# A change to a kernel

A Trainium2 kernel in raw Bass. Each change is traced through the code before it is run; then its result is given, and at the end why.

## The inputs

From the reference program:

~~~python
kernel_name = 'mk_hybrid_d1_jaxref_r8_733ad4'
~~~

The reference program's inputs, by name, type and shape:

~~~text
L0_attn_a_hidden_states: float32 [4, 1024, 128]
L0_attn_a_qkv_w: float32 [384, 128]
L0_attn_a_q_norm_w: float32 [128]
L0_attn_a_k_norm_w: float32 [128]
L0_attn_a_lr_proj_w: float32 [12, 128]
L0_attn_a_lr_proj_b: float32 [12]
L0_attn_a_w0: float32 [4, 64, 32]
L0_attn_a_w1: float32 [4, 32, 64]
L0_attn_a_w2: float32 [4, 64, 32]
L0_attn_b_Wq: float32 [128, 128]
L0_attn_b_bq: float32 [128]
L0_attn_b_Wk: float32 [128, 128]
L0_attn_b_bk: float32 [128]
L0_attn_b_Wv: float32 [128, 128]
L0_attn_b_bv: float32 [128]
L0_attn_b_Wo: float32 [128, 128]
L0_attn_b_bo: float32 [128]
L0_ffn_gate_w: float32 [8, 128]
L0_ffn_gate_proj_w: float32 [8, 256, 128]
L0_ffn_up_proj_w: float32 [8, 256, 128]
L0_ffn_down_proj_w: float32 [8, 128, 256]
~~~

## The kernel

This version passes the check below. Parts that the changes do not touch are left out, as marked.

~~~python
import concourse.bass as bass
from concourse import mybir
import math
from contextlib import ExitStack
F32, F32R, BF16, I32 = mybir.dt.float32, mybir.dt.float32r, mybir.dt.bfloat16, mybir.dt.int32
ALU = mybir.AluOpType
ACT = mybir.ActivationFunctionType
AX = mybir.AxisListType
P = 128
BATCH, SEQ, D = 4, 1024, 128
TOKENS = BATCH * SEQ
LN_EPS = 1e-5
EXPERTS = 8
CAPACITY = int(1.25 * TOKENS / EXPERTS)
GROUP = 512
BUFFERS = 2
TILES = SEQ // P
HEADS, HS = 16, 8
ROT = HS // 2
# ... lines 20 to 23 left out
CHUNKS = SEQ // CHUNK
# ... lines 25 to 28 left out
def fast_weight_inputs(nc, x_in, tok_out, t_out, w_in, lr_bias, norm_w, consts):
    ctx = ExitStack()
    with ctx:
        sb = lambda n, shape, dt=F32: ctx.enter_context(nc.sbuf_tensor(f"prep_{n}", shape, dt))
        ps = lambda n, shape: ctx.enter_context(nc.psum_tensor(f"prep_{n}", shape, F32))
        sem = lambda n: ctx.enter_context(nc.semaphore(f"prep_{n}"))
# ... lines 35 to 38 left out
        ident = sb("ident", [P, P])
        negh = sb("negh", [P, TILES * 2])
        xb = sb("xb", [P, TILES, D])
        stats = sb("stats", [P, TILES, 6])
        mv = sb("mv", [P, TILES, 2])
        vareps = sb("vareps", [P, TILES])
        rstd = sb("rstd", [P, TILES])
        xn = sb("xn", [P, TILES, D])
# ... lines 47 to 67 left out
        tok = sb("tok", [P, CHUNKS, 2, 3 * D])
# ... lines 69 to 72 left out
        x_loaded, tok_stored, t_stored = sem("x_loaded"), sem("tok_stored"), sem("t_stored")
        stats_done, rstd_done, xn_done, xt_psum, xt_done = sem("stats_done"), sem("rstd_done"), sem("xn_done"), sem("xt_psum"), sem("xt_done")
# ... lines 75 to 83 left out
        def batches(engine, body):
            with engine.Fori(0, BATCH // 2 - 1) as i:
                body(i * 2, 0, 2)
                body(i * 2 + 1, 1, 2)
            body(BATCH - 2, 0, 1)
            body(BATCH - 1, 1, 0)
        @block.sync
        def _(sp):
# ... lines 92 to 96 left out
            def batch(b, s, left):
# ... lines 98 to 107 left out
        def _(pool):
# ... lines 109 to 115 left out
            def batch(b, s, left):
# ... lines 117 to 135 left out
        def _(act):
            def load(b):
                wait(act, xn_done, b)
                act.dma_start(xb[:], x_in[bass.ds(b, 1)].rearrange("a (j p) d -> p (a j) d", p=P)).then_inc(x_loaded, 16)
# ... lines 140 to 146 left out
            def batch(b, s, left):
# ... lines 148 to 176 left out
        def _(pe):
# ... lines 178 to 190 left out
            def batch(b, s, left):
# ... lines 192 to 204 left out
        def _(dve):
# ... lines 206 to 213 left out
            def normalize(b, after_transposes=True):
                dve.wait_ge(rstd_done, b + 1)
                if after_transposes:
                    dve.wait_ge(xt_psum, b)
                for j in range(TILES):
                    last = nc.vector.tensor_scalar(xn[:, j], xb[:, j], mv[:, j, 0:1], rstd[:, j:j + 1], ALU.subtract, ALU.mult)
                last.then_inc(xn_done, 1)
            def batch(b, s, left):
# ... lines 222 to 282 left out
def fast_weight_stage(nc, x_in, x_out, tok_in, t_in, w_start, consts, expert):
    H, HID, DH = FW_HEADS, FW_HID, FW_D
    ctx = ExitStack()
    with ctx:
        sb = lambda n, shape, dt=F32: ctx.enter_context(nc.sbuf_tensor(f"fw_{n}", shape, dt))
        sem = lambda n: ctx.enter_context(nc.semaphore(f"fw_{n}"))
        ident = sb("ident", [P, P])
# ... lines 290 to 294 left out
        tok = sb("tok", [P, 2 * BATCH, 3 * D])
# ... lines 296 to 322 left out
        weights_in, setup, waits_passed = sem("weights_in"), sem("setup"), sem("waits_passed")
        tok_in_s, kv_in_s, q_in_s, x_in_s, x_stored = sem("tok_loaded"), sem("kv_loaded"), sem("q_loaded"), sem("x_loaded"), sem("x_stored")
        norm_sq, norm_root, state_done, turned = sem("norm_sq"), sem("norm_root"), sem("state_done"), sem("turned")
        wb_act, wb_dve = sem("wb_act"), sem("wb_dve")
        kv_psum, tanh_done, sg_done, v_done, dgate_done, back_dve, back_pool = (sem(n) for n in ("kv_psum", "tanh_done", "sg_done", "v_done", "dgate_done", "back_dve", "back_pool"))
        dw_psum, rs_done, fro_psum, fro_done, root_done, start_done = (sem(n) for n in ("dw_psum", "rs_done", "fro_psum", "fro_done", "root_done", "start_done"))
        a_psum, a_done, aa_psum, m_done, xy_psum, xy_done = (sem(n) for n in ("a_psum", "a_done", "aa_psum", "m_done", "xy_psum", "xy_done"))
        q_psum, qth_done, prod_done, o_psum, o_done = (sem(n) for n in ("q_psum", "qth_done", "prod_done", "o_psum", "o_done"))
# ... lines 331 to 334 left out
        zeros_set = sem("zeros_set")
# ... lines 336 to 345 left out
        def _(sp):
# ... lines 347 to 350 left out
            def load_tok(c):
                sp.dma_start(tok[:], tok_in[bass.ds(c, 1)].rearrange("a p b n -> (a p) b n")).then_inc(tok_in_s, 16)
            def load_kv(c):
                sp.dma_start(Tkv[:], t_in[bass.ds(c, 1)].rearrange("a p b k n -> (a p) b k n")[:, :, 1:3]).then_inc(kv_in_s, 16)
            def load_q(c):
                sp.dma_start(Tq[:], t_in[bass.ds(c, 1)].rearrange("a p b k n -> (a p) b k n")[:, :, 0]).then_inc(q_in_s, 16)
            def load_x(c):
                for b in range(BATCH):
                    sp.dma_start(xc[:, 2 * b:2 * b + 2], x_in[b].rearrange("(c j p) d -> c p j d", c=CHUNKS, p=P)[bass.ds(c, 1)].rearrange("a p j d -> (a p) j d")).then_inc(x_in_s, 16)
            def store_x(c):
                wait(sp, o_done, 1 + (c + 1) * BATCH)
                for b in range(BATCH):
                    sp.dma_start(x_out[b].rearrange("(c j p) d -> c p j d", c=CHUNKS, p=P)[bass.ds(c, 1)].rearrange("a p j d -> (a p) j d"), xo[:, 2 * b:2 * b + 2]).then_inc(x_stored, 16)
# ... lines 364 to 368 left out
            for dst, src in expert["loads"]:
                sp.dma_start(dst[:], src).then_inc(expert["loaded"], 16)
# ... lines 371 to 377 stand in the diff
                wait(sp, dw_psum, c + 1)
                load_kv(c + 1)
# ... lines 380 to 384 left out
        def root_of_squares(norms):
            nc.gpsimd.tensor_tensor(norms[:], ssq[:], half[:], ALU.pow).then_inc(norm_root, 1)
        @block.gpsimd
        def _(pool):
# ... lines 389 to 393 left out
            with pool.Fori(0, CHUNKS - 1) as c:
# ... lines 395 to 404 left out
                nc.gpsimd.tensor_tensor(froot[:], fro[:], half[:, 0:12], ALU.pow).then_inc(root_done, 1)
# ... lines 406 to 415 left out
        def _(act):
            act.wait_ge(setup, SETUP)
            act.wait_ge(weights_in, 3 * 16)
            def distribute(c):
# ... lines 420 to 422 left out
                act.wait_ge(turned, c + 1)
# ... lines 424 to 428 left out
            def query_tanh(c, b):
                act.wait_ge(q_psum, c * BATCH + b + 1)
                nc.scalar.activation(qth[:], banks[:, 6], ACT.Tanh, scale=0.5).then_inc(qth_done, 1)
            with act.Fori(0, CHUNKS - 1) as c:
                distribute(c)
                for b in range(BATCH):
# ... lines 435 to 441 left out
                    nc.scalar.activation(hb[s][:], gate_up[:, :, 256:512], ACT.Copy).then_inc(tanh_done, 1)
# ... lines 443 to 565 left out
        def _(dve):
# ... lines 567 to 600 left out
            def polynomial(it, step, g):
                dve.wait_ge(aa_psum, step + g + 1)
                nc.vector.scalar_tensor_tensor(M[g][:], banks[:, g].rearrange("p (b n) -> p b n", b=BATCH), NEWTON[it][2], T1[g][:],
                                               ALU.mult, ALU.add).then_inc(m_done, 1)
# ... lines 605 to 608 left out
            with dve.Fori(0, CHUNKS - 1) as c:
                distribute(c)
                for b in range(BATCH):
# ... lines 612 to 618 left out
                    nc.vector.scalar_tensor_tensor(v[s][:], gba, 1.0, sg[s][:], ALU.add, ALU.subtract).then_inc(v_done, 1)
# ... lines 620 to 674 left out
                add_output(CHUNKS - 1, b)
LISTS = 2 * EXPERTS
# ... lines 677 to 684 stand in the diff
    parts = {n: sb(n, F32R) for n in ("wg_hi", "wg_lo", "wu_hi", "wu_lo")}
    wg, wu = (sb(n, of=whole) for n in ("wg", "wu"))
    return {
        **parts, "wd": wd[:].rearrange("p e (k d) -> p e k d", k=2),
        "split": ((wg, (parts["wg_hi"], parts["wg_lo"])), (wu, (parts["wu_hi"], parts["wu_lo"]))),
        "loads": ((wg, gate_proj), (wu, up_proj), (wd, down_proj.rearrange("p e k d -> p e (k d)"))),
# ... lines 691 to 701 stand in the diff
        ps = lambda n, shape: ctx.enter_context(nc.psum_tensor(f"{name}_{n}", shape, F32))
        sems = []
        def sem(n):
            sems.append(nc.alloc_semaphore(name=f"{name}_{n}"))
            return sems[-1]
        wg_hi, wg_lo, wu_hi, wu_lo, wd = (weights[n] for n in ("wg_hi", "wg_lo", "wu_hi", "wu_lo", "wd"))
        wr = sb("wr", [P, EXPERTS])
        ident = sb("ident", [P, P])
        tri_f = sb("tri_f", [P, P])
        tri = sb("tri", [P, P], BF16)
# ... lines 712 to 726 stand in the diff
        rstd = sb("rstd", [P, quarters, tiles])
        xT = [sb(f"xT{s}", [P, 2, 512]) for s in range(2)]
# ... lines 729 to 735 left out
        top = sb("top", [P, 2, tiles])
        chosen = sb("chosen", [P, tiles + 1, 2, EXPERTS], BF16)
        wsum = sb("wsum", [P, tiles])
        rank = sb("rank", [P, tiles, 2, EXPERTS])
        carry = sb("carry", [P, 2, EXPERTS])
        within = sb("within", [P, tiles, 2, EXPERTS])
# ... lines 742 to 755 stand in the diff
        ps_y = [ps(f"ps_y{s}", [P, 4, D]) for s in range(2)]
        logits = [ps_g[s][:, 0:tiles * EXPERTS].rearrange("p (j e) -> p j e", e=EXPERTS) for s in range(2)]
        counts_all = [ps_u[s][:, 0:(tiles + 1) * 2 * EXPERTS].rearrange("p (j k e) -> p j k e", k=2, e=EXPERTS) for s in range(2)]
        weights_in, x_loaded = sem("weights_in"), [sem(f"x_loaded{b}") for b in range(quarters)]
        setup, iotas, tri_cast = sem("setup"), sem("iotas"), sem("tri_cast")
        stats_done, rstd_done, xn_done, xt_psum, xt_done = sem("stats_done"), sem("rstd_done"), sem("xn_done"), sem("xt_psum"), sem("xt_done")
# ... lines 762 to 805 stand in the diff
                pool.wait_ge(stats_done, b + 1)
                pool.drain()
                nc.gpsimd.tensor_scalar(vareps[:], mv[:, b, :, 1], LN_EPS, None, ALU.add)
                pool.drain()
                nc.gpsimd.tensor_tensor(rstd[:, b], vareps[:], negh[:], ALU.pow).then_inc(rstd_done, 1)
            for b in range(quarters):
                rsqrt(b)
            pool.wait_ge(weights["cleared"], len(weights["to_clear"]) * 16)
            for k in range(2):
                for b in range(quarters):
# ... lines 816 to 835 stand in the diff
            nc.scalar.activation(tri[:], tri_f[:], ACT.Copy).then_inc(tri_cast, 1)
            def copy_xt(b):
                for h in range(2):
# ... lines 839 to 841 left out
                    nc.scalar.activation(xT[b % 2][:, h], ps_t[h][:], ACT.Copy).then_inc(xt_done, 1)
            copy_xt(0)
            for b in range(quarters):
                act.wait_ge(lsub_done, b + 1)
                nc.scalar.activation(prob[:], lsub[:], ACT.Exp).then_inc(exp_done, 1)
                if b + 1 < quarters:
                    copy_xt(b + 1)
            def hi(n):
                first, end = BLOCKS[n % PER]
                size = P * (end - first)
                act.wait_ge(t_psum, n + 1)
# ... lines 853 to 868 stand in the diff
                size = P * (end - first)
                for k in range(2):
                    act.wait_ge(gu_done, 2 * n + k + 1)
                    if n >= 1:
                        act.wait_ge(hid_done, 2 * (n - 1) + k + 1)
                    nc.scalar.activation(gated[k][:, 0:size], ps_g[k][:, 0:size], ACT.Silu).then_inc(silu_done, 1)
# ... lines 875 to 882 stand in the diff
            pe.wait_ge(setup, SETUP)
            def transposes(b):
                pe.wait_ge(xn_done, b + 1)
                for h in range(2):
# ... lines 887 to 893 stand in the diff
                if b >= 2:
                    pe.wait_ge(lsub_done, b - 1)
# ... lines 896 to 911 left out
            for b in range(quarters):
                if b + 1 < quarters:
                    transposes(b + 1)
                    router(b + 1)
                ranks(b)
            def turn(n):
                i, (first, end) = n // PER, BLOCKS[n % PER]
                if first == 0:
                    pe.wait_ge(xs_loaded[i % RING], (i // RING + 1) * 16)
# ... lines 921 to 928 stand in the diff
                size, half = P * (end - first), slice(k * P, (k + 1) * P)
                if k == 0:
# ... lines 931 to 933 left out
                for out, w_hi, w_lo in ((ps_g[k], wg_hi, wg_lo), (ps_u[k], wu_hi, wu_lo)):
                    nc.tensor.matmul(out[:, 0:size], w_hi[:, e, half], xT_hi[n % 2][:, 0:size], start=True, stop=False)
# ... lines 936 to 938 left out
            def down(n):
                e, (first, end) = n // PER % EXPERTS, BLOCKS[n % PER]
                pe.wait_ge(hid_done, 2 * n + 2)
                if n >= 2:
                    pe.wait_ge(y_done, n - 1)
# ... lines 944 to 947 left out
            pe.wait_ge(ranks_read, quarters)
# ... lines 949 to 958 left out
        def _(dve):
            def statistics(b):
                dve.drain()
                dve.wait_ge(x_loaded[b], 16)
                for j in range(tiles):
                    nc.vector.bn_stats(stats[:, j], xb[:, b * tiles + j])
                dve.drain()
                for j in range(tiles):
                    last = nc.vector.bn_aggr(mv[:, b, j], stats[:, j])
                last.then_inc(stats_done, 1)
            def normalize(b):
# ... lines 970 to 976 stand in the diff
            def probabilities(b):
                dve.wait_ge(logits_done, b + 1)
                nc.vector.reduce_max(lmax[:], logits[b % 2], AX.X)
                dve.drain()
                nc.vector.tensor_tensor(lsub[:], logits[b % 2], row(lmax[:]), ALU.subtract).then_inc(lsub_done, 1)
# ... lines 982 to 1008 left out
            def shares():
                nc.vector.tensor_tensor(wsum[:], top[:, 0], top[:, 1], ALU.add)
                dve.drain()
                nc.vector.tensor_scalar(wsum[:], wsum[:], 1e-9, None, ALU.add)
                dve.drain()
                nc.vector.reciprocal(wsum[:], wsum[:])
# ... lines 1015 to 1022 stand in the diff
                dve.drain()
                nc.vector.tensor_tensor(carry[:], carry[:], total, ALU.add).then_inc(ranks_read, 1)
                nc.vector.scalar_tensor_tensor(within[:], rank[:], float(CAPACITY), chosen[:, 0:tiles], ALU.is_le, ALU.mult)
                nc.vector.tensor_tensor(rank[:], rank[:], base[:].unsqueeze(1).broadcast_to([P, tiles, 2, EXPERTS]), ALU.add)
                dve.drain()
                nc.vector.reduce_sum(kept[:], within[:], AX.X)
                nc.vector.tensor_tensor(rank[:], rank[:], chosen[:, 0:tiles], ALU.mult)
# ... lines 1030 to 1046 stand in the diff
            statistics(1)
            statistics(2)
            statistics(3)
            dve.wait_ge(weights_in, 4 * 16)
            for b in range(quarters):
                probabilities(b)
                if b + 1 < quarters:
                    normalize(b + 1)
                normalize_probabilities(b)
# ... lines 1056 to 1074 stand in the diff
                size = P * (end - first)
                for k in range(2):
                    if k == 1 and n + 1 < blocks:
                        lo(n + 1)
                    dve.wait_ge(silu_done, 2 * n + k + 1)
# ... lines 1080 to 1087 stand in the diff
    ctx = ExitStack()
    with ctx:
        sb = lambda n, shape, dt=F32: ctx.enter_context(nc.sbuf_tensor(f"att_{n}", shape, dt))
        ps = lambda n, shape: ctx.enter_context(nc.psum_tensor(f"att_{n}", shape, F32))
        sem = lambda n: ctx.enter_context(nc.semaphore(f"att_{n}"))
# ... lines 1093 to 1096 left out
        ident = sb("ident", [P, P])
# ... lines 1098 to 1101 left out
        negh = sb("negh", [P, TILES])
        xb = sb("xb", [P, TILES, D])
        res = sb("res", [P, TILES, D])
        stats = sb("stats", [P, TILES, 6])
        mv = sb("mv", [P, TILES, 2])
        vareps = sb("vareps", [P, TILES])
        rstd = sb("rstd", [P, TILES])
        xn = sb("xn", [P, TILES, D])
        xT = sb("xT", [P, SEQ])
        qkv = sb("qkv", [P, TILES, 3 * D])
        JH = TILES * HEADS
        turned = [sb(f"turned{k}", [P, JH, ROT]) for k in range(2)]
# ... lines 1114 to 1129 left out
        yT = sb("yT", [P, SEQ])
        ps1 = [ps(f"ps1{s}", [P, 512]) for s in range(2)]
        ps2 = [ps(f"ps2{s}", [P, 2, 512]) for s in range(2)]
        pso = ps("pso", [P, 512])
        psm = ps("psm", [P, 512])
# ... lines 1135 to 1141 stand in the diff
        s2_done, exp_done, pv_done, o_copied, out_done = sem("s2_done"), sem("exp_done"), sem("pv_done"), sem("o_copied"), sem("out_done")
        QUADS = HEADS // QUAD
        MAX_STEPS = [(j, c) for j in range(TILES) for c in range(1 + (j >= 4))]
        EXP_STEPS = [(c, i) for c in range(2) for i in range(4 * c + 4)]
        STEPS = len(MAX_STEPS)
# ... lines 1147 to 1153 stand in the diff
        class Slot:
            def __init__(self, b, t, start, first=False, prep=False, output=False, last=False):
                self.b, self.t, self.G, self.start, self.first, self.prep, self.output = b, t, b * QUADS + t, start, first, prep, output
                self.more1, self.more2 = not (last and t == QUADS - 1), not (last and t >= QUADS - 2)
                places = {**COMMON, **(PREP if prep else {}), **(VALUES if t == QUADS - 1 and not last else {}), **(OUTPUT if output else {})}
                absent = (["o1"] if first else []) + ([] if self.more2 else ["k", "q1"]) + ([] if self.more1 else ["q2"])
                self.uses = {place: places[place] for place in sorted(places, key=IN_ORDER) if places[place] not in absent}
# ... lines 1161 to 1170 left out
        def batch_slots(b, last=False, body=None):
            slots = []
# ... lines 1173 to 1189 left out
        def _(sp):
            for count in (misc_free, o_copied):
                sp.sem_inc(count, 1)
            batch = lambda x, b: x[bass.ds(b, 1)].rearrange("a (j p) d -> p (a j) d", p=P)
            sp.dma_start(xb[:], batch(x_in, 0)).then_inc(x_loaded, 16)
# ... lines 1195 to 1197 left out
            sp.dma_start(res[:], batch(x_in, 0)).then_inc(res_loaded, 16)
            def place_keys(count, t):
                wait(sp, misc_free, 1 + count + 1)
                for h in range(QUAD):
                    rows = slice(32 * h, 32 * h + 32)
                    sp.dma_start(kT[t][h][rows, :], kT_all[rows, :]).then_inc(k_placed, 16)
# ... lines 1204 to 1207 left out
            with sp.Fori(0, BATCH - 1) as b:
                wait(sp, xn_done, b + 1)
                sp.dma_start(xb[:], batch(x_in, b + 1)).then_inc(x_loaded, 16)
                for S in batch_slots(b):
                    if S.output:
                        wait(sp, out_done, 2 * b + 2)
                        sp.dma_start(batch(x_out, b), res[:]).then_inc(x_stored, 16)
                    place_keys(S.count("k"), (S.t + 2) % QUADS)
                wait(sp, x_stored, b * 16 + 16)
                sp.dma_start(res[:], batch(x_in, b + 1)).then_inc(res_loaded, 16)
# ... lines 1218 to 1221 left out
            sp.dma_start(batch(x_out, BATCH - 1), res[:]).then_inc(x_stored, 16)
            sp.wait_ge(x_stored, BATCH * 16)
        def rotate(engine, k):
            even = qkv[:, :, 128 * k:128 * k + 64].rearrange("p j (h r) -> p j h r", r=ROT)
            odd = qkv[:, :, 128 * k + 64:128 * k + 128].rearrange("p j (h r) -> p j h r", r=ROT)
            for t, half, factor in ((turned[k], even, cs[:, :, 0]), (turned2[k], odd, cs[:, :, 1])):
                engine.tensor_tensor(t[:].rearrange("p (j h) r -> p j h r", h=HEADS), half, factor.unsqueeze(2).broadcast_to([P, TILES, HEADS, ROT]), ALU.mult)
        def split(engine, k, n):
            rest = turned2[k] if n == 0 else parts[k][:, :, n - 1]
            engine.drain()
            engine.tensor_tensor(turned[k][:], turned[k][:], rest[:] if n == 0 else rest, ALU.subtract)
            engine.drain()
            return engine.tensor_copy(parts[k][:, :, n], turned[k][:])
        @block.gpsimd
        def _(pool):
            pool.memset(negh[:], -0.5).then_inc(setup, 1)
            pool.memset(v1[:], 0.0).then_inc(setup, 1)
            pool.drain()
            pool.memset(v1[:, :, HS:HS + 1], 1.0).then_inc(setup, 1)
            pool.wait_ge(setup, SETUP)
            def rsqrt(batch):
# ... lines 1243 to 1249 stand in the diff
            def stack_maxima(G, t):
                wait(pool, quad_max, G + 1)
                source = nm
                for n in range(3):
                    place = qm_rows[t % 2][:, :, :, 24 + n]
                    nc.gpsimd.tensor_copy(place, source[:])
                    pool.drain()
                    if n < 2:
                        nc.gpsimd.tensor_tensor(nm2[:], source[:], place, ALU.subtract)
                        pool.drain()
                        source = nm2
                pool.engine_nop().then_inc(max_stacked, 1)
            def add_output_bias(batch):
                wait(pool, res_loaded, batch * 16 + 16)
                nc.gpsimd.tensor_tensor(res[:], res[:], bo[:].unsqueeze(1).broadcast_to([P, TILES, D]), ALU.add).then_inc(res_biased, 1)
            def slot(S):
                if S.prep:
                    rsqrt(S.b + 1)
                if S.more2:
# ... lines 1269 to 1271 left out
                    copy_queries(S.G + 2, (S.t + 2) % QUADS)
                if S.more1:
# ... lines 1274 to 1283 stand in the diff
            pool.wait_ge(misc_free, 1 + first_count("qk3") + 1)
            rotate(nc.gpsimd, 1)
            for n in range(3):
                last = split(nc.gpsimd, 1, n)
            last.then_inc(k_split, 1)
# ... lines 1289 to 1299 left out
        def _(act):
            act.wait_ge(weights_in, 7 * 16)
            nc.scalar.activation(identb[:], ident[:], ACT.Copy).then_inc(casts, 1)
            nc.scalar.activation(mask[:], mask_f[:], ACT.Copy).then_inc(casts, 1)
            act.wait_ge(setup, SETUP)
            def from_misc(count, dst, source=psm):
                act.wait_ge(misc_full, count + 1)
                nc.scalar.activation(dst, source, ACT.Copy).then_inc(misc_free, 1)
            def keys_from_misc(count, G):
# ... lines 1309 to 1311 left out
                nc.scalar.activation(kT_all[:], psm_b, ACT.Copy).then_inc(misc_free, 1)
# ... lines 1313 to 1330 left out
            def place_values(batch):
                nc.scalar.activation(v1[:].rearrange("p (j h) r -> p j h r", h=HEADS)[:, :, :, 0:HS],
                                     qkv[:, :, 2 * D:3 * D].rearrange("p j (h r) -> p j h r", r=HS), ACT.Copy).then_inc(v_placed, 1)
            def copy_output(G, c):
                act.wait_ge(pv_done, G * STEPS + (STEPS if c else 4))
                nc.scalar.activation(oT[:, c], pso[:], ACT.Copy).then_inc(o_copied, 1)
            def exponential(G, n, pair):
                c, i = EXP_STEPS[n]
                size = 512 - max(0, i - 4 * c) * P
                act.wait_ge(s2_done, G * (2 * STEPS) + (2 * n + pair) + 1)
                nc.scalar.activation(prob[(2 * n + pair) % 4][:, :, 0:size], ps2[pair][:, :, 0:size], ACT.Exp, scale=SCORE_SCALE).then_inc(exp_done, 1)
# ... lines 1342 to 1394 left out
        def _(pe):
# ... lines 1396 to 1434 left out
            def max_step(G, t, n, heads=range(QUAD)):
                j, c = MAX_STEPS[n]
                size = min(512, P * (j + 1) - 512 * c)
# ... lines 1438 to 1447 left out
            def exp_step(G, t, n, pair):
                c, i = EXP_STEPS[n]
                first = max(512 * c, P * i)
                size = 512 * (c + 1) - first
# ... lines 1452 to 1505 left out
            pe.wait_ge(xn_done, 1)
# ... lines 1507 to 1536 left out
        def _(dve):
            def maxima(G, t, n, heads=range(QUAD)):
                j, c = MAX_STEPS[n]
                size = min(512, P * (j + 1) - 512 * c)
                for h in heads:
                    dve.wait_ge(s1_done, G * (STEPS * QUAD) + (n * QUAD + h + 1))
                    nc.vector.reduce_max(mx[:, c, j, h:h + 1], ps1[(n * QUAD + h) % 2][:, 0:size], AX.X).then_inc(max_done, 1)
# ... lines 1544 to 1551 left out
            def statistics(batch):
                dve.wait_ge(x_loaded, batch * 16 + 16)
                for j in range(TILES):
                    nc.vector.bn_stats(stats[:, j], xb[:, j])
                dve.drain()
# ... lines 1557 to 1567 stand in the diff
                    heads = psm[:].rearrange("p (j h r) -> p j h r", h=QUAD, r=32)
                    quad = (t - n) % QUADS
# ... lines 1570 to 1574 left out
                elif use[0:2] == "qk":
                    dve.wait_ge(misc_full, count + 1)
                    nc.vector.tensor_tensor(qkv[:, 2 * n:2 * n + 2, 0:2 * D], psm[:].rearrange("p (j d) -> p j d", j=2),
                                            bias[:, 0:2 * D].unsqueeze(1).broadcast_to([P, 2, 2 * D]), ALU.add).then_inc(misc_free, 1)
                elif use[0] == "v":
                    dve.wait_ge(misc_full, count + 1)
                    nc.vector.tensor_tensor(qkv[:, 4 * n:4 * n + 4, 2 * D:3 * D], psm[:].rearrange("p (j d) -> p j d", j=4),
                                            bias[:, 2 * D:3 * D].unsqueeze(1).broadcast_to([P, 4, D]), ALU.add).then_inc(misc_free, 1)
                elif use[0:3] == "out":
                    if n == 0:
                        dve.wait_ge(res_biased, batch + 1)
                    dve.wait_ge(misc_full, count + 1)
                    nc.vector.tensor_tensor(res[:, 4 * n:4 * n + 4], res[:, 4 * n:4 * n + 4], psm[:].rearrange("p (j d) -> p j d", j=4), ALU.add).then_inc(misc_free, 1)
                    dve.drain()
                    nc.vector.engine_nop().then_inc(out_done, 1)
            def slot(S):
                for n in range(STEPS):
# ... lines 1592 to 1594 left out
                    if (n - 1, "end") in S.uses:
                        use = S.uses[n - 1, "end"]
# ... lines 1597 to 1599 left out
                    if (n, "mid") in S.uses:
                        consume(S.uses[n, "mid"], S.count(S.uses[n, "mid"]), S.t, S.b - 1)
                    if quad:
# ... lines 1603 to 1626 stand in the diff
            nc.vector.memset(k_rows[:, :, 24:27], 1.0)
            dve.wait_ge(weights_in, 7 * 16)
            for n, use in enumerate(FIRST_USES[0:first_count("v0")]):
# ... lines 1630 to 1638 left out
            last.then_inc(q_split, 1)
# ... lines 1640 to 1654 left out
def block(nc, x, out, fast_qkv, fast_norm, fast_lr_bias, fast_start, att_qkv, att_bias, att_out, att_out_bias,
          router, gate_proj, up_proj, down_proj, ident, block_ones, tri, rev, mask, cs):
    consts = {"ident": ident, "block_ones": block_ones, "tri": tri, "rev": rev, "mask": mask, "cs": cs}
# ... lines 1658 to 1674 stand in the diff
    c = lambda t: np.ascontiguousarray(t, dtype=t.dtype)
    def rope_halves(t):
# ... lines 1677 to 1698 left out
def constants():
# ... lines 1700 to 1703 left out
    time, pair = np.arange(1, SEQ + 1, dtype=f)[:, None], np.arange(ROT, dtype=f)
# ... lines 1705 to 1724 left out
~~~

## The check

Each version is built for the chip and then run in the instruction-level simulator with its race detector on. The run must end, and the outputs must be finite and agree with the reference within bounds. A version can fail by a data race, a semaphore race, a deadlock, NaN or inf, wrong values, a read of memory that it has not written, or a refusal by the build. The simulator fills memory that was never written with NaN and refuses most reads of bytes that still belong to an earlier tile. The race detector takes semaphore waits and drains, with what follows from them, as order. Queue order serves between TensorE's matmuls and transposes, except in the row-tile case below; on another engine it does not order a compute instruction's write after an earlier compute instruction's read, whatever the distance. It also counts as data races, when nothing orders them, two engines on one PSUM bank and 32-partition quadrant, reads included; two matmuls from different row tiles of one tiling mode into one bank and quadrant; and two Pool instructions in which different Q7 cores both read or both write the same 16 partitions, the cores being counted from each operand's start partition. A wait on an engine's compute instruction covers its earlier compute instructions. Most reads of SBUF or PSUM bytes last written under another tensor's name are refused, padding included.

## Change 1, to the kernel above

~~~diff
--- before.py
+++ after.py
@@ -371,7 +371,7 @@
             sp.wait_ge(zeros_set, 1)
             for region in expert["to_clear"]:
                 spread = region.rearrange("(p r) n -> p (r n)", p=P)
-                size = 8 * region.shape[1]
+                size = min(ZEROS, spread.shape[1])
                 times = spread.shape[1] // size
                 sp.dma_start(spread.rearrange("p (a n) -> p a n", n=size), zeros[:, 0:size].unsqueeze(1).broadcast_to([P, times, size])).then_inc(expert["cleared"], 16)
             with sp.Fori(0, CHUNKS - 1) as c:
@@ -677,8 +677,7 @@
 SLOTS = LISTS * CAPACITY
 LIST_TILES = CAPACITY // P
 BLOCKS = ((0, 3), (3, LIST_TILES))
-ROW = D + 2
-ZEROS = 8 * ROW
+ZEROS = 8 * D
 def expert_weights(nc, ctx, whole, gate_proj, up_proj, down_proj, cleared):
     sb = lambda n, dt=F32, of=ctx: of.enter_context(nc.sbuf_tensor(f"expert_{n}", [P, EXPERTS, 2 * P], dt))
     wd = sb("wd")
@@ -691,11 +690,12 @@
         "loaded": ctx.enter_context(nc.semaphore("expert_weights_loaded")),
         "cleared": ctx.enter_context(nc.semaphore("expert_buffers_cleared")), "to_clear": cleared,
     }
-def expert_stage(nc, name, x, x_out, slots, gate_w, weights, consts):
+def expert_stage(nc, name, x_in, x_out, slots, results, gate_w, weights, consts):
     quarters, tiles, TILE_COUNT = BATCH, TILES, TOKENS // P
     PER = len(BLOCKS)
     blocks = LISTS * PER
     RING = 6
+    Y_RING = 4
     ctx = ExitStack()
     with ctx:
         sb = lambda n, shape, dt=F32: ctx.enter_context(nc.sbuf_tensor(f"{name}_{n}", shape, dt))
@@ -712,15 +712,12 @@
         ones = sb("ones", [P, P], BF16)
         rev = sb("rev", [P, 4, EXPERTS])
         negh = sb("negh", [P, tiles])
-        ids = sb("ids", [P, TILE_COUNT], I32)
         base = sb("base", [P, 2, EXPERTS])
         spare_slot = sb("spare_slot", [P, TILE_COUNT, 2])
         spare_slot_i = sb("spare_slot_i", [P, TILE_COUNT, 2], I32)
-        spare_token = sb("spare_token", [P, LISTS, LIST_TILES])
-        spare_token_i = sb("spare_token_i", [P, LISTS, LIST_TILES], I32)
         base_i = sb("base_i", [P, 2, EXPERTS], I32)
         xb = sb("xb", [P, TILE_COUNT, D])
-        rows = sb("rows", [P, TILE_COUNT, D + 4])
+        rows = sb("rows", [P, TILE_COUNT, D])
         stats = sb("stats", [P, tiles, 6])
         mv = sb("mv", [P, quarters, tiles, 2])
         vareps = sb("vareps", [P, tiles])
@@ -742,14 +739,16 @@
         kept = sb("kept", [P, tiles, 2])
         place = sb("place", [P, tiles, 2])
         place_i = [sb(f"place_i{b}", [P, tiles, 2], I32) for b in range(quarters)]
-        xs = [sb(f"xs{s}", [P, LIST_TILES, ROW]) for s in range(RING)]
-        empty = sb("empty", [P, LIST_TILES])
-        back_i = sb("back_i", [P, LISTS, LIST_TILES], I32)
+        fetch = sb("fetch", [P, tiles, 2])
+        fetch_i = [sb(f"fetch_i{b}", [P, tiles, 2], I32) for b in range(quarters)]
+        share = sb("share", [P, TILE_COUNT, 2])
+        xs = [sb(f"xs{s}", [P, LIST_TILES, D]) for s in range(RING)]
         xT_hi = [sb(f"xT_hi{s}", [P, 512], F32R) for s in range(2)]
         xT_lo = [sb(f"xT_lo{s}", [P, 512], F32R) for s in range(2)]
         gated = [sb(f"gated{k}", [P, 512]) for k in range(2)]
         hid = [[sb(f"hid{s}{k}", [P, 512]) for k in range(2)] for s in range(2)]
-        ys = [sb(f"ys{e}", [P, LIST_TILES, D]) for e in range(EXPERTS)]
+        ys = [sb(f"ys{s}", [P, LIST_TILES, D]) for s in range(Y_RING)]
+        fetched = [sb(f"fetched{k}", [P, TILE_COUNT, D]) for k in range(2)]
         ps_t = [ps(f"ps_t{s}", [P, 512]) for s in range(2)]
         ps_g = [ps(f"ps_g{k}", [P, 512]) for k in range(2)]
         ps_u = [ps(f"ps_u{k}", [P, 512]) for k in range(2)]
@@ -762,44 +761,48 @@
         logits_done, lsub_done, exp_done, chosen_done, ranks_done, ranks_read, placed = (
             sem(n) for n in ("logits_done", "lsub_done", "exp_done", "chosen_done", "ranks_done", "ranks_read", "placed"))
         slots_written = [sem(f"slots_written{k}") for k in range(2)]
-        xs_loaded, back_done = [sem(f"xs_loaded{s}") for s in range(RING)], sem("back_done")
+        xs_loaded = [sem(f"xs_loaded{s}") for s in range(RING)]
         t_psum, hi_done, lo_done = sem("t_psum"), sem("hi_done"), sem("lo_done")
         gu_done, silu_done, hid_done, y_psum, y_done = sem("gu_done"), sem("silu_done"), sem("hid_done"), sem("y_psum"), sem("y_done")
-        added, stored = [sem(f"added{e}") for e in range(EXPERTS)], sem("stored")
+        y_stored = [sem(f"y_stored{s}") for s in range(Y_RING)]
+        fetches, summed, stored = [[sem(f"fetched{k}{b}") for b in range(quarters)] for k in range(2)], sem("summed"), sem("stored")
         SETUP = 4
         block = ctx.enter_context(nc.Block())
-        x_in = x[0:TOKENS].rearrange("(b j p) d -> b p j d", b=BATCH, p=P)
+        by_quarter = lambda t: t.rearrange("b (j p) d -> b p j d", p=P)
         @block.sync
         def _(sp):
             for b in range(2):
-                sp.dma_start(xb[:, b * tiles:(b + 1) * tiles], x_in[b]).then_inc(x_loaded[b], 16)
+                sp.dma_start(xb[:, b * tiles:(b + 1) * tiles], by_quarter(x_in)[b]).then_inc(x_loaded[b], 16)
             for dst, src in ((wr, gate_w), (ident, consts["ident"]), (tri_f, consts["tri"]), (rev, consts["rev"])):
                 sp.dma_start(dst[:], src).then_inc(weights_in, 16)
             for b in range(2, quarters):
-                sp.dma_start(xb[:, b * tiles:(b + 1) * tiles], x_in[b]).then_inc(x_loaded[b], 16)
-            for i in range(LISTS):
+                sp.dma_start(xb[:, b * tiles:(b + 1) * tiles], by_quarter(x_in)[b]).then_inc(x_loaded[b], 16)
+            def load(i):
                 if i % EXPERTS == 0:
                     sp.wait_ge(slots_written[i // EXPERTS], TILE_COUNT * 16)
                 if i >= RING:
                     sp.wait_ge(t_psum, (i - RING + 1) * PER)
-                    sp.wait_ge(y_done, (i - RING + 1) * PER)
-                    sp.wait_ge(back_done, i - RING + 1)
                 sp.dma_start(xs[i % RING][:], slots[i * CAPACITY:(i + 1) * CAPACITY].rearrange("(j p) n -> p j n", p=P)).then_inc(xs_loaded[i % RING], 16)
-            if x_out is not None:
-                for e in range(EXPERTS):
-                    sp.wait_ge(added[e], 2 * LIST_TILES * 16)
-                for b in range(BATCH):
-                    sp.dma_start(x_out[b], x[b * SEQ:(b + 1) * SEQ]).then_inc(stored, 16)
-                sp.wait_ge(stored, BATCH * 16)
+            for i in range(RING):
+                load(i)
+            for i in range(LISTS):
+                for n, (first, end) in enumerate(BLOCKS):
+                    sp.wait_ge(y_done, i * PER + n + 1)
+                    rows_of = i % EXPERTS * CAPACITY
+                    sp.dma_start(results[i // EXPERTS][rows_of + first * P:rows_of + end * P].rearrange("(j p) d -> p j d", p=P), ys[i % Y_RING][:, first:end]).then_inc(y_stored[i % Y_RING], 16)
+                if i + RING < LISTS:
+                    load(i + RING)
+            for b in range(quarters):
+                sp.wait_ge(summed, b + 1)
+                sp.dma_start(by_quarter(x_out)[b], xb[:, b * tiles:(b + 1) * tiles]).then_inc(stored, 16)
+            sp.wait_ge(stored, quarters * 16)
         @block.gpsimd
         def _(pool):
             pool.memset(negh[:], -0.5).then_inc(setup, 1)
             pool.memset(ones[:], 1.0).then_inc(setup, 1)
             pool.memset(carry[:], 0.0).then_inc(setup, 1)
             pool.memset(chosen[:], 0.0).then_inc(setup, 1)
-            pool.iota(ids[:], [[P, TILE_COUNT]], base=1, channel_multiplier=1).then_inc(iotas, 1)
             pool.iota(spare_slot_i[:], [[P, TILE_COUNT], [TOKENS, 2]], base=SLOTS, channel_multiplier=1).then_inc(iotas, 1)
-            pool.iota(spare_token_i[:], [[CAPACITY, LISTS], [P, LIST_TILES]], base=TOKENS + 1, channel_multiplier=1).then_inc(iotas, 1)
             pool.iota(base_i[:], [[EXPERTS * CAPACITY, 2], [CAPACITY, EXPERTS]], base=-1, channel_multiplier=0).then_inc(iotas, 1)
             pool.wait_ge(setup, SETUP)
             def rsqrt(b):
@@ -816,20 +819,13 @@
                     if k == 0:
                         pool.wait_ge(placed, b + 1)
                     for j in range(tiles):
-                        source = rows[:, b * tiles + j, 2:2 + ROW] if k == 0 else rows[:, b * tiles + j, 0:ROW]
-                        pool.indirect_dma_start(slots, bass.IndirectOffsetOnAxis(ap=place_i[b][:, j, k:k + 1], axis=0), source, None).then_inc(slots_written[k], 16)
-            for i in range(LISTS):
-                k, e = i // EXPERTS, i % EXPERTS
-                if i == EXPERTS:
-                    for first in range(EXPERTS):
-                        pool.wait_ge(added[first], LIST_TILES * 16)
-                pool.wait_ge(back_done, i + 1)
-                for n, (first, end) in enumerate(BLOCKS):
-                    pool.wait_ge(y_done, i * PER + n + 1)
-                    for j in range(first, end):
-                        pool.indirect_dma_start(x, bass.IndirectOffsetOnAxis(ap=back_i[:, i, j:j + 1], axis=0), ys[e][:, j], None, compute_op=ALU.add).then_inc(added[e], 16)
-            for e in range(EXPERTS):
-                pool.wait_ge(added[e], 2 * LIST_TILES * 16)
+                        pool.indirect_dma_start(slots, bass.IndirectOffsetOnAxis(ap=place_i[b][:, j, k:k + 1], axis=0), rows[:, b * tiles + j], None).then_inc(slots_written[k], 16)
+            for k in range(2):
+                for s in range(Y_RING):
+                    pool.wait_ge(y_stored[s], (k + 1) * (EXPERTS // Y_RING) * PER * 16)
+                for b in range(quarters):
+                    for j in range(tiles):
+                        pool.indirect_dma_start(fetched[k][:, b * tiles + j], None, results[k], bass.IndirectOffsetOnAxis(ap=fetch_i[b][:, j, k:k + 1], axis=0)).then_inc(fetches[k][b], 16)
         @block.scalar
         def _(act):
             act.wait_ge(weights_in, 4 * 16)
@@ -853,16 +849,12 @@
                 if n >= 2:
                     act.wait_ge(gu_done, 2 * (n - 1))
                 nc.scalar.activation(xT_hi[n % 2][:, 0:size], ps_t[n % 2][:, 0:size], ACT.Copy).then_inc(hi_done, 1)
-            def weigh(n):
+            def copy_y(n):
                 i, (first, end) = n // PER, BLOCKS[n % PER]
-                k, e = i // EXPERTS, i % EXPERTS
                 act.wait_ge(y_psum, n + 1)
-                if k and first == 0:
-                    act.wait_ge(added[e], LIST_TILES * 16)
-                for j in range(first, end):
-                    share = xs[i % RING][:, j, D + 1:D + 2] if k == 0 else xs[i % RING][:, j, 0:1]
-                    last = nc.scalar.activation(ys[e][:, j], ps_y[n % 2][:, j - first], ACT.Copy, scale=share)
-                last.then_inc(y_done, 1)
+                if i >= Y_RING and first == 0:
+                    act.wait_ge(y_stored[i % Y_RING], i // Y_RING * PER * 16)
+                nc.scalar.activation(ys[i % Y_RING][:, first:end], ps_y[n % 2][:, 0:end - first], ACT.Copy).then_inc(y_done, 1)
             hi(0)
             for n in range(blocks):
                 first, end = BLOCKS[n % PER]
@@ -875,8 +867,8 @@
                     if k == 0 and n + 1 < blocks:
                         hi(n + 1)
                 if n >= 1:
-                    weigh(n - 1)
-            weigh(blocks - 1)
+                    copy_y(n - 1)
+            copy_y(blocks - 1)
         @block.tensor
         def _(pe):
             pe.wait_ge(weights_in, 4 * 16)
@@ -887,7 +879,7 @@
                     if b >= 1:
                         pe.wait_ge(xt_done, 2 * (b - 1) + h + 1)
                     for j in range(4):
-                        last = nc.tensor.transpose(ps_t[h][:, j * P:(j + 1) * P], rows[:, b * tiles + 4 * h + j, 2:2 + D], ident[:])
+                        last = nc.tensor.transpose(ps_t[h][:, j * P:(j + 1) * P], rows[:, b * tiles + 4 * h + j], ident[:])
                     last.then_inc(xt_psum, 1)
             def router(b):
                 pe.wait_ge(xt_done, 2 * b + 2)
@@ -921,8 +913,7 @@
                 if n >= 2:
                     pe.wait_ge(lo_done, n - 1)
                 for j in range(first, end):
-                    source = xs[i % RING][:, j, 0:D] if i < EXPERTS else xs[i % RING][:, j, 2:2 + D]
-                    last = nc.tensor.transpose(ps_t[n % 2][:, (j - first) * P:(j - first + 1) * P], source, ident[:])
+                    last = nc.tensor.transpose(ps_t[n % 2][:, (j - first) * P:(j - first + 1) * P], xs[i % RING][:, j], ident[:])
                 last.then_inc(t_psum, 1)
             def gate_up(n, k):
                 e, (first, end) = n // PER % EXPERTS, BLOCKS[n % PER]
@@ -970,7 +961,7 @@
                 dve.wait_ge(rstd_done, b + 1)
                 for j in range(tiles):
                     t = b * tiles + j
-                    last = nc.vector.tensor_scalar(rows[:, t, 2:2 + D], xb[:, t], mv[:, b, j, 0:1], rstd[:, b, j:j + 1], ALU.subtract, ALU.mult)
+                    last = nc.vector.tensor_scalar(rows[:, t], xb[:, t], mv[:, b, j, 0:1], rstd[:, b, j:j + 1], ALU.subtract, ALU.mult)
                 last.then_inc(xn_done, 1)
             def row(t):
                 return t.unsqueeze(2).broadcast_to([P, tiles, EXPERTS])
@@ -1015,8 +1006,8 @@
                 dve.drain()
             def places(b):
                 token = slice(b * tiles, (b + 1) * tiles)
-                nc.vector.tensor_tensor(rows[:, token, D + 3], top[:, 0], wsum[:], ALU.mult)
-                nc.vector.tensor_tensor(rows[:, token, 0], top[:, 1], wsum[:], ALU.mult)
+                for k in range(2):
+                    nc.vector.tensor_tensor(share[:, token, k], top[:, k], wsum[:], ALU.mult)
                 dve.wait_ge(ranks_done, b + 1)
                 counts, total = counts_all[b % 2][:, 0:tiles], counts_all[b % 2][:, tiles]
                 nc.vector.tensor_tensor(rank[:], counts, carry[:].unsqueeze(1).broadcast_to([P, tiles, 2, EXPERTS]), ALU.add)
@@ -1030,17 +1021,18 @@
                 dve.drain()
                 nc.vector.reduce_sum(place[:], rank[:], AX.X)
                 dve.drain()
+                for k in range(2):
+                    nc.vector.scalar_tensor_tensor(fetch[:, :, k], place[:, :, k], float(-(k + 1) * EXPERTS * CAPACITY), kept[:, :, k], ALU.add, ALU.mult)
+                dve.drain()
                 nc.vector.tensor_tensor(place[:], place[:], spare_slot[:, token], ALU.subtract)
                 dve.drain()
+                nc.vector.tensor_scalar(fetch_i[b][:], fetch[:], float(EXPERTS * CAPACITY), None, ALU.add)
                 nc.vector.tensor_tensor(place[:], place[:], kept[:], ALU.mult)
                 dve.drain()
                 nc.vector.tensor_tensor(place_i[b][:], place[:], spare_slot[:, token], ALU.add).then_inc(placed, 1)
             statistics(0)
-            dve.wait_ge(iotas, 4)
-            nc.vector.tensor_copy(rows[:, :, 1], ids[:])
-            nc.vector.tensor_copy(rows[:, :, D + 2], ids[:])
+            dve.wait_ge(iotas, 2)
             nc.vector.tensor_copy(spare_slot[:], spare_slot_i[:])
-            nc.vector.tensor_copy(spare_token[:], spare_token_i[:])
             nc.vector.tensor_copy(base[:], base_i[:])
             dve.wait_ge(setup, SETUP)
             normalize(0)
@@ -1056,19 +1048,11 @@
                 choices(b)
                 shares()
                 places(b)
-            def returns(i):
-                dve.wait_ge(xs_loaded[i % RING], (i // RING + 1) * 16)
-                number = xs[i % RING][:, :, D] if i < EXPERTS else xs[i % RING][:, :, 1]
-                dve.drain()
-                nc.vector.scalar_tensor_tensor(empty[:], number, 0.0, spare_token[:, i], ALU.is_equal, ALU.mult)
-                dve.drain()
-                nc.vector.scalar_tensor_tensor(back_i[:, i], number, -1.0, empty[:], ALU.add, ALU.add).then_inc(back_done, 1)
             def lo(n):
                 first, end = BLOCKS[n % PER]
                 size = P * (end - first)
                 dve.wait_ge(hi_done, n + 1)
                 nc.vector.tensor_tensor(xT_lo[n % 2][:, 0:size], ps_t[n % 2][:, 0:size], xT_hi[n % 2][:, 0:size].bitcast(F32), ALU.subtract).then_inc(lo_done, 1)
-            returns(0)
             lo(0)
             for n in range(blocks):
                 first, end = BLOCKS[n % PER]
@@ -1080,8 +1064,15 @@
                     if n >= 2:
                         dve.wait_ge(y_psum, n - 1)
                     nc.vector.tensor_tensor(hid[n % 2][k][:, 0:size], gated[k][:, 0:size], ps_u[k][:, 0:size], ALU.mult).then_inc(hid_done, 1)
-                if n % PER == PER - 1 and n + 1 < blocks:
-                    returns(n // PER + 1)
+            for k in range(2):
+                for b in range(quarters):
+                    dve.wait_ge(fetches[k][b], tiles * 16)
+                    if k:
+                        dve.drain()
+                    for t in range(b * tiles, (b + 1) * tiles):
+                        last = nc.vector.scalar_tensor_tensor(xb[:, t], fetched[k][:, t], share[:, t, k:k + 1], xb[:, t], ALU.mult, ALU.add)
+                    if k:
+                        last.then_inc(summed, 1)
     nc.clear_and_free_semaphores(sems)
     nc.all_engine_barrier()
 def causal_attention_stage(nc, x_in, x_out, w_qkv, b_qkv, w_o, b_o, consts):
@@ -1135,7 +1126,7 @@
         psm_b = psm[:].bitcast(BF16)
         weights_in, setup, zeroed, casts, waits_passed = sem("weights_in"), sem("setup"), sem("zeroed"), sem("casts"), sem("waits_passed")
         x_loaded, res_loaded, res_biased, x_stored = sem("x_loaded"), sem("res_loaded"), sem("res_biased"), sem("x_stored")
-        stats_done, rstd_done, xn_done, q_split, k_split = sem("stats_done"), sem("rstd_done"), sem("xn_done"), sem("q_split"), sem("k_split")
+        stats_done, xn_done, q_split, k_split = sem("stats_done"), sem("xn_done"), sem("q_split"), sem("k_split")
         q_stacked, k_stacked, q_copied, k_placed, v_placed = sem("q_stacked"), sem("k_stacked"), sem("q_copied"), sem("k_placed"), sem("v_placed")
         misc_full, misc_free = sem("misc_full"), sem("misc_free")
         s1_done, max_done, quad_max, max_stacked = sem("s1_done"), sem("max_done"), sem("quad_max"), sem("max_stacked")
@@ -1147,7 +1138,7 @@
         assert len(EXP_STEPS) == STEPS
         LEAD = 4
         COMMON = {(1, "end"): "o1", (5, "end"): "k", (6, "end"): "q1", (7, "end"): "o0", (10, "end"): "q2"}
-        PREP = {(4, "mid"): "x0", (5, "mid"): "x1", (7, "mid"): "qk0", (8, "mid"): "qk1", (9, "mid"): "qk2", (10, "mid"): "qk3"}
+        PREP = {(3, "mid"): "x0", (4, "mid"): "x1", (6, "mid"): "qk0", (7, "mid"): "qk1", (8, "mid"): "qk2", (9, "mid"): "qk3"}
         VALUES = {(2, "mid"): "v0", (3, "mid"): "v1"}
         OUTPUT = {(2, "end"): "y0", (3, "mid"): "y1", (3, "end"): "out0", (4, "mid"): "out1"}
         IN_ORDER = lambda place: (place[0], place[1] == "end")
@@ -1243,7 +1234,11 @@
                 wait(pool, stats_done, batch + 1)
                 nc.gpsimd.tensor_scalar(vareps[:], mv[:, :, 1], LN_EPS, None, ALU.add)
                 pool.drain()
-                nc.gpsimd.tensor_tensor(rstd[:], vareps[:], negh[:], ALU.pow).then_inc(rstd_done, 1)
+                nc.gpsimd.tensor_tensor(rstd[:], vareps[:], negh[:], ALU.pow)
+                pool.drain()
+                for j in range(TILES):
+                    last = nc.gpsimd.tensor_scalar(xn[:, j], xb[:, j], mv[:, j, 0:1], rstd[:, j:j + 1], ALU.subtract, ALU.mult)
+                last.then_inc(xn_done, 1)
             def copy_queries(G, t):
                 of_quad = q_rows[:].rearrange("p (j h) r -> p j h r", h=HEADS)[:, :, QUAD * t:QUAD * (t + 1), 0:24]
                 nc.gpsimd.tensor_copy(qm_rows[t % 2][:, :, :, 0:24], of_quad).then_inc(q_copied, 1)
@@ -1274,10 +1269,11 @@
                     stack_maxima(S.G + 1, (S.t + 1) % QUADS)
                 if S.prep:
                     wait(pool, misc_free, 1 + S.count("qk3") + 1)
-                    rotate(nc.gpsimd, 1)
-                    for n in range(3):
-                        last = split(nc.gpsimd, 1, n)
-                    last.then_inc(k_split, 1)
+                    for k, done in ((0, q_split), (1, k_split)):
+                        rotate(nc.gpsimd, k)
+                        for n in range(3):
+                            last = split(nc.gpsimd, k, n)
+                        last.then_inc(done, 1)
                 if S.t == 1:
                     add_output_bias(S.b)
             rsqrt(0)
@@ -1557,11 +1553,6 @@
                 for j in range(TILES):
                     last = nc.vector.bn_aggr(mv[:, j], stats[:, j])
                 last.then_inc(stats_done, 1)
-            def normalize(batch):
-                dve.wait_ge(rstd_done, batch + 1)
-                for j in range(TILES):
-                    last = nc.vector.tensor_scalar(xn[:, j], xb[:, j], mv[:, j, 0:1], rstd[:, j:j + 1], ALU.subtract, ALU.mult)
-                last.then_inc(xn_done, 1)
             def consume(use, count, t, batch):
                 n = int(use[-1]) if use[-1] in "0123" else 0
                 if use in ("o0", "o1"):
@@ -1603,24 +1594,12 @@
                         maxima(*quad, [3])
                     if n == STEPS - LEAD - 1 and S.more1:
                         negate_maxima(S.G + 1)
-                    if S.prep and n == 1:
+                    if S.prep and n == 0:
                         statistics(S.b + 1)
-                    if S.prep and n == 3:
-                        normalize(S.b + 1)
-                    if S.prep and n == 10:
-                        dve.drain()
-                        rotate(nc.vector, 0)
-                    if S.prep and n == 11:
-                        split(nc.vector, 0, 0)
-                    if S.t == 2 and S.more2 and n < 2:
-                        last = split(nc.vector, 0, n + 1)
-                        if n == 1:
-                            last.then_inc(q_split, 1)
             nc.vector.engine_nop().then_inc(exp_done, BUFFERS)
             nc.vector.engine_nop().then_inc(max_done, BUFFERS)
             statistics(0)
             nc.vector.memset(k_rows[:], 0.0)
-            normalize(0)
             for zeros in [q_rows] + qm_rows:
                 nc.vector.memset(zeros[:], 0.0)
             dve.drain()
@@ -1658,17 +1637,17 @@
     scratch = lambda n, shape: nc.dram_tensor(n, shape, F32, kind="Internal").ap()
     tok = scratch("tok", [CHUNKS, P, 2 * BATCH, 3 * D])
     turned = scratch("turned", [CHUNKS, P, BATCH, 3, CHUNK])
-    x1, x2 = (scratch(f"x{n}", [TOKENS + SLOTS, D]) for n in (1, 2))
-    batches = lambda t: t[0:TOKENS].rearrange("(b n) d -> b n d", b=BATCH)
-    slots = [scratch(f"slots{n}", [SLOTS + 2 * TOKENS, ROW]) for n in range(2)]
+    x1, x2, x3 = (scratch(f"x{n}", [BATCH, SEQ, D]) for n in (1, 2, 3))
+    slots = [scratch(f"slots{n}", [SLOTS + 2 * TOKENS, D]) for n in range(2)]
+    results = [[scratch(f"results{n}{k}", [SLOTS // 2 + P, D]) for k in range(2)] for n in range(2)]
     with ExitStack() as ctx:
         with ExitStack() as whole:
-            weights = expert_weights(nc, ctx, whole, gate_proj, up_proj, down_proj, [t[0:SLOTS] for t in slots] + [t[TOKENS:] for t in (x1, x2)])
+            weights = expert_weights(nc, ctx, whole, gate_proj, up_proj, down_proj, [t[0:SLOTS] for t in slots] + [t[SLOTS // 2:] for pair in results for t in pair])
             fast_weight_inputs(nc, x, tok, turned, fast_qkv, fast_lr_bias, fast_norm, consts)
-            fast_weight_stage(nc, x, batches(x1), tok, turned, fast_start, consts, weights)
-        expert_stage(nc, "moe1", x1, None, slots[0], router, weights, consts)
-        causal_attention_stage(nc, batches(x1), batches(x2), att_qkv, att_bias, att_out, att_out_bias, consts)
-        expert_stage(nc, "moe2", x2, out, slots[1], router, weights, consts)
+            fast_weight_stage(nc, x, x1, tok, turned, fast_start, consts, weights)
+        expert_stage(nc, "moe1", x1, x2, slots[0], results[0], router, weights, consts)
+        causal_attention_stage(nc, x2, x3, att_qkv, att_bias, att_out, att_out_bias, consts)
+        expert_stage(nc, "moe2", x3, out, slots[1], results[1], router, weights, consts)
 def layouts(i):
     import numpy as np
     a = {k: np.asarray(v) for k, v in i.items()}
~~~

### Trace

1. Hunks in order.
   - Clearing loop: `size = min(ZEROS, spread.shape[1])`.
   - `ZEROS = 8 * D`, `ROW` gone.
   - `expert_stage` takes `x_in`, `results`; `Y_RING = 4`.
   - `ids`, `spare_token`, `empty`, `back_i` go; `rows` and `xs` narrow to D; `fetch`, `fetch_i`, `share`, `fetched` arrive; `ys` is a ring of four.
   - Semaphores `y_stored`, `fetches`, `summed` replace `added`, `back_done`.
   - SP stores ys to `results`, then xb to `x_out`; Pool gathers results; ACT `copy_y` replaces `weigh`.
   - PE reads `rows`/`xs` unsliced; DVE computes `share`, `fetch_i` and sums into `xb`.
   - Attention: `rstd_done` gone; PREP places one step earlier; normalization and the q rotation/splits move from DVE to Pool; statistics at n == 0.
   - `block`: separate x1, x2, x3, `results` tensors, new clear list.

2. Clearing. SLOTS = 16*640 = 10240. A slots region spreads to [128, 80*128 = 10240]; size 1024, times 10. A results region is rows 5120..5247, spreading to [128, 128]; size 128, times 1. All divide exactly. There are 2+4 = 6 regions, and the Pool wait is `len(weights["to_clear"]) * 16`, which follows. Closed.

3. SBUF. Per partition: weights 40960, xb 16384, rows 16384, fetched 32768, xs 15360, xT 8192, hi/lo 8192, gated 4096, hid 8192, ys 10240. That is 160768, with small tensors of a few KiB beside it. The Trainium skill's SBUF page gives about 208 KiB usable, so the margin is tens of KiB. Closed.

4. Is the gather index right? For a kept token, `place` after the reduction is k*5120 + e*640 + pos, since `base_i` has strides 5120 and 640. `fetch` is (place − (k+1)*5120)*kept, and `fetch_i` adds 5120, giving e*640 + pos. SP stores list i = 8k+e into `results[k]` at `i % EXPERTS * CAPACITY` = e*640. These agree. An unkept token gives 0 + 5120, the cleared row, below 5248. All numbers are below 2^24. Closed.

5. DVE hazards there. `place` is reduced, drained, read by `fetch`, drained, then rewritten. `fetch` is read two drains after its write and rewritten next quarter after more drains. `fetch_i[b]` precedes the instruction with `.then_inc(placed, 1)`, and Pool waits `placed` b+1 for all four quarters in its k = 0 scatter. A wait on that instruction covers the earlier ones. `share` follows the drain ending `shares()` and has many drains before its final read.

6. Does `iotas` still reach its wait? Two of four iotas are removed, leaving `spare_slot_i` and `base_i`; `dve.wait_ge(iotas, 2)`. `setup` keeps four memsets against SETUP = 4.

7. xs ring. Trip i = 0..5: loads without a ring wait, after slots_written[0] reaches 512. load(6) follows the stores of list 0 and waits t_psum >= 2, both blocks of list 0; load(8) also waits slots_written[1]; load(15) waits t_psum >= 20. The remaining xs readers are the PE transposes, which t_psum covers. The removed ACT and DVE waits went with the removed xs reads.

8. ys ring. ACT at i = 4 waits y_stored[0] >= 32: both list 0 block stores. At i = 8 it waits 64, at i = 12 it waits 96. ys0 is not overwritten before its stores complete. SP waits y_done 1, 2 for list 0, 17, 18 for list 8, 32 last. `copy_y` reads 3 then 2 tiles of ps_y, matching `first:end`.

9. Can Pool's wait y_stored[s] >= 64 be met by mixed increments? DMA increments come piecewise from up to 16 engines, so the order matters. Increments above 64 on s = 0 come from list 8, whose store needs y_done 17, which needs ACT to have passed y_stored[0] >= 64. So value 64 means exactly lists 0 and 4. The same holds for s = 1..3, and 128 is the final total. Between two blocks of one list no wait picks an intermediate count. Closed.

10. Is there a cycle? SP at list i waits ACT; ACT needs stores of i−4, already issued; PE needs xs i, loaded after the stores of i−6. load(8) needs the k = 1 scatter, which Pool issues before any y_stored wait. No cycle.

11. DRAM ordering. Pool reads `results[k]` after all four y_stored waits, and the cleared tail after the `cleared` wait. Stores to `results[1]` may overlap gathers of `results[0]`, but those are different tensors. Slots rows left unscattered are cleared, so the gathered data are finite.

12. Final sum. Each `fetches[k][b]` receives 8 DMAs = 128, and `tiles * 16` = 128, the full total. For k = 0 `xb` gets the first product; for k = 1 a drain precedes the read of `xb`. Earlier reads of `xb` by bn_stats and normalize are many drains back. SP waits `summed` b+1, then stores; each quarter's last instruction covers its eight. `xb` still holds the unnormalized residual. `stored` ends at 64. The result matches the old accumulation: the same two shares multiply the same lists.

13. Attention, Pool normalization. `wait(pool, stats_done, batch + 1)`, vareps, drain, pow, drain, then xn. Could `mv`, `rstd` or `xb` be overwritten early? SP reloads xb after `wait(sp, xn_done, b + 1)`, DVE statistics wait x_loaded, and Pool's next pass waits stats_done. So every rewrite follows xn_done, which covers the reads. Could xn be overwritten while PE transposes the previous batch? DVE reaches statistics after consuming the qk uses of that batch through misc_full, which PE raises after the transposes. Ordered. The operands are all SBUF, so Pool may read them.

14. q rotation on Pool. qkv is written by DVE's qk0..qk3, and Pool waits misc_free past qk3. The next overwrite of qkv needs misc_full from PE, after transposes fed by Pool's next xn, which sits after these splits in Pool order and carries a semaphore. `split` drains between `turned` and `parts` steps. DVE's initial writes of `turned[0]` precede its prep-slot misc_free increments. The readers of `parts[0]` and their waits are left out; the verdict does not rest on them. q_split still gets one increment per prep.

15. PREP places. x0 at (3, "mid") would collide with y1 in an output slot, but the old x1/x0 set already held (4, "mid") against out1, so `{**...}` would have lost x0 there. The removed `S.t == 2` continuation puts prep at slot t = 1, and VALUES belongs to t = 3. No collision follows. Order of uses is x0, x1, k, qk0, q1, qk1, o0, qk2, qk3, q2, with counts derived from the sorted dictionary. PE's and ACT's slot bodies are left out.

16. Is Pool stalled against DVE or PE? In the prep slot Pool needs statistics (n = 0), then quad_max, issued at n = 12−4−1 = 7, then qk3 at step 9. Its xn comes before both. The previous slot's Pool work needs that slot's maxima. The removed DVE wait and drains guarded the removed DVE arithmetic. No cycle.

17. Weighing. No fault follows from the printed lines. The riskiest new access is Pool's gather from `results[0]` while y_stored goes on counting; `act.wait_ge(y_stored[i % Y_RING], i // Y_RING * PER * 16)` closes it by holding later stores back. The remaining doubt is in omitted attention lines around q stacking. The forecast is a pass.

Verdict before the run: it passes the check (chance of passing: 83 in 100).

### Result

The version passed the check. It also gave the right result on a Trainium2 chip.

## Why change 1 passed

A near version failed with a data race:

~~~text
RaceCondition: Single-core race (core 0)
WRITE(moe1_place) without proper synchronization with prior op READ(moe1_place) which is DVE instruction #637, but this WRITE is only synchronized with DVE instructions through #636.
Prior Instruction I-4358 : DVE TensorScalarPtr out=[dt.float32@moe1_fetch_set:[[16, 128], [2, 8]]] in=[dt.float32@moe1_place_set:[[16, 128], [2, 8]], -5120, dt.float32@moe1_kept_set:[[16, 128], [2, 8]]] op0=AluOpType.add reverse0=False op1=AluOpType.mult reverse1=False apply_transpose=False is_tensor_scalar_addr=False is_scalar_tensor_tensor=True is_tensor_tensor_scan=False negate_second_output=False 
[cut]
~~~

From that version to this one:

~~~diff
--- before.py
+++ after.py
@@ -1024,4 +1024,5 @@
                 for k in range(2):
                     nc.vector.scalar_tensor_tensor(fetch[:, :, k], place[:, :, k], float(-(k + 1) * EXPERTS * CAPACITY), kept[:, :, k], ALU.add, ALU.mult)
+                dve.drain()
                 nc.vector.tensor_tensor(place[:], place[:], spare_slot[:, token], ALU.subtract)
                 dve.drain()
~~~

The change inserts new readers of `place` in `places(b)`. `reduce_sum(place[:], rank[:], AX.X)` fills it, then two `scalar_tensor_tensor` instructions read it to form `fetch`, for k = 0 and k = 1. Next `tensor_tensor(place[:], place[:], spare_slot[:, token], ALU.subtract)` overwrites it in place. The `dve.drain()` between the readers and that write keeps the version right.

The near version lacks exactly that drain. Its message names a `WRITE(moe1_place)` not ordered after DVE instruction #637, which reads `moe1_place` with the constant -5120. That constant is `float(-(k + 1) * EXPERTS * CAPACITY)` at k = 0: 8 × 640 = 5120. The report is cut before the writer, which is likely the subtraction. The cover through #636 fits the drain before the loop.

The rule is the check's own: on VectorE, queue order does not place a write after an earlier read. The Trainium skill's VectorE page warns about read-after-write without a semaphore. This version also ran correctly on the chip; no chip run of the near version is shown.

The gather holds too: `pool.wait_ge(y_stored[s], ...)` waits for 64 per ring slot at k = 0, and list 8 cannot be copied into `ys0` before ACT has seen 64.

The trace in hindsight. The forecast was right. Step 5 decided it: it walks `place` as "reduced, drained, read by `fetch`, drained, then rewritten", the very drain the near version lacks. Step 17 ranks the gather as riskier, though step 5 holds the lines of the recorded failure.

Step 15 is false in one count: "Order of uses is x0, x1, k, qk0, q1, qk1, o0, qk2, qk3, q2". `COMMON` also holds `(1, "end"): "o1"`, absent only in a first slot, so a later prep slot has eleven uses with o1 first.

Steps 14 and 15 rest partly on left-out attention bodies (readers of `parts[0]`, slots of PE and ACT); the pass settles those doubts for the check.

To carry over. When a change adds a VectorE reader of a slice of a tile that the next VectorE instruction overwrites in place as a whole, look for a drain or wait between that read and the write, because this check does not accept queue order there.
